# A change to a kernel

A Trainium2 kernel in Tile. Each change is traced through the code before it is run; then its result is given, and at the end why.

## The inputs

From the reference program:

~~~python
kernel_name = 'mk_recurrent_d2_jaxref_r8_d9c046'
~~~

The reference program's inputs, by name, type and shape:

~~~text
L0_attn_x: float32 [4, 1024, 128]
L0_attn_Wq: float32 [128, 128]
L0_attn_bq: float32 [128]
L0_attn_Wk: float32 [128, 128]
L0_attn_bk: float32 [128]
L0_attn_Wv: float32 [128, 128]
L0_attn_bv: float32 [128]
L0_attn_Wo: float32 [128, 128]
L0_attn_bo: float32 [128]
L0_attn_rel_table: float32 [255, 8]
L0_ffn_gate_w: float32 [128, 8]
L0_ffn_gate_b: float32 [8]
L0_ffn_expert_w: float32 [8, 128, 128]
L0_ffn_expert_b: float32 [8, 128]
L1_attn_Wq: float32 [128, 128]
L1_attn_Wk: float32 [128, 128]
L1_attn_Wv: float32 [128, 128]
L1_attn_Wo: float32 [128, 128]
L1_attn_lq1: float32 [8]
L1_attn_lk1: float32 [8]
L1_attn_lq2: float32 [8]
L1_attn_lk2: float32 [8]
L1_ffn_router_w: float32 [8, 128]
L1_ffn_w1: float32 [8, 256, 128]
L1_ffn_b1: float32 [8, 256]
L1_ffn_w2: float32 [8, 128, 256]
L1_ffn_b2: float32 [8, 128]
~~~

## The kernel

This version passes the check below. Parts that the changes do not touch are left out, as marked.

~~~python
import math
from contextlib import ExitStack
import concourse.bass as bass
import concourse.tile as tile
from concourse import mybir
from concourse._compat import with_exitstack
from concourse.masks import make_identity
# ... lines 8 to 13 stand in the diff
P = 128
NB = 4
NT = 8
S = NT * P
NH = 16
HD = 8
HG = 4
NG = NH // HG
NQ = 4
NE = 8
FF = 256
EPS = 1e-5
LAMBDA_INIT = 0.8 - 0.6 * math.exp(-0.3 * 6)
FMAX = 3.4028234663852886e38
FLOOR = -3.4028232635611926e38
MASK = -3.0e38
GW = 512
BW = 3 * P
# ... lines 32 to 37 stand in the diff
    nc = tc.nc
    keep = ctx.enter_context(tc.tile_pool(name="keep", bufs=1))
    kept = ctx.enter_context(tc.tile_pool(name="kept", bufs=1, space=bass.MemoryType.DRAM))
    x1d = [kept.tile([P, NT, P], F32, tag=f"x1d{b}", name=f"x1d{b}") for b in range(NB)]
    g1d = [kept.tile([P, NT, P], F32, tag=f"g1d{b}", name=f"g1d{b}") for b in range(NB)]
    flag = keep.tile([1, 1], I32, tag="flag", name="flag")
    with ExitStack() as inner:
# ... lines 45 to 49 left out
def both_layers(ctx, tc, a, out, x1d, g1d, flag):
    nc = tc.nc
    const = ctx.enter_context(tc.tile_pool(name="const", bufs=1))
    one = ctx.enter_context(tc.tile_pool(name="one", bufs=1))
    two = ctx.enter_context(tc.tile_pool(name="two", bufs=2))
    three = ctx.enter_context(tc.tile_pool(name="three", bufs=3))
    four = ctx.enter_context(tc.tile_pool(name="four", bufs=4))
    six = ctx.enter_context(tc.tile_pool(name="six", bufs=6))
    dram = ctx.enter_context(tc.tile_pool(name="dram", bufs=2, space=bass.MemoryType.DRAM))
    dconst = ctx.enter_context(tc.tile_pool(name="dconst", bufs=1, space=bass.MemoryType.DRAM))
    ps_t = ctx.enter_context(tc.tile_pool(name="ps_t", bufs=2, space=bass.MemoryType.PSUM))
# ... lines 61 to 63 left out
    def bank():
        return ps_m.tile([P, 512], F32, tag="bank", name="bank")
    def small(shape, tag, dtype=F32):
        return two.tile(shape, dtype, tag=tag, name=tag)
    def big(name, shape=(P, NT, P), dtype=F32):
        return four.tile(list(shape), dtype, tag="big", name=name)
    def over(t, shape):
        return t.unsqueeze(2).to_broadcast(shape)
# ... lines 72 to 75 left out
    def load(shape, tag, src, pool=None):
# ... lines 77 to 79 left out
    def transposed(dst, srcs, act=False):
        for k in range(0, len(srcs), 4):
            part = srcs[k : k + 4]
            ps = bank()
            for m, src in enumerate(part):
                nc.tensor.transpose(ps[:, m * P : (m + 1) * P], src, ident)
            (nc.scalar.copy if act else nc.vector.tensor_copy)(
                dst[:, k : k + len(part), :],
                ps[:, : len(part) * P].rearrange("p (m f) -> p m f", f=P),
            )
# ... lines 90 to 95 left out
    tables = []
    for lo, n, at in ((127, 128, 0), (0, 127, 128)):
        src = a["L0_attn_rel_table"][lo : lo + n, :]
# ... lines 99 to 102 left out
        nat = two.tile([P, 4, P], F32, tag="part", name="wnat")
# ... lines 104 to 123 left out
    nc.gpsimd.iota(
        order,
        pattern=[[1, NE]],
        base=-NE,
        channel_multiplier=0,
        allow_small_or_imprecise_dtypes=True,
    )
    def triangle(tag, pattern, channel):
        wide = one.tile([P, P], F32, tag="wide", name="wide")
        nc.gpsimd.memset(wide, 0.0)
        nc.gpsimd.affine_select(
            out=wide,
            in_=wide,
            compare_op=ALU.is_ge,
            fill=MASK,
            base=0,
            pattern=[[pattern, P]],
            channel_multiplier=channel,
        )
        t = const.tile([P, P], BF16, tag=tag, name=tag)
        nc.vector.tensor_copy(t, wide)
# ... lines 145 to 156 stand in the diff
            in_=flip,
            compare_op=ALU.not_equal,
            fill=1.0,
            base=-(P - 1),
            pattern=[[1, P]],
            channel_multiplier=1,
        )
        ps = bank()
        for n, at, nat in tables:
            rep = one.tile([n, NH, HD], F32, tag=f"relrep{at}", name="relrep")
            nc.vector.tensor_copy(rep, nat.unsqueeze(1).to_broadcast([n, NH, HD]))
            nc.tensor.matmul(
                ps[:, at : at + n],
                lhsT=rep.rearrange("p h d -> p (h d)"),
                rhs=flip[:n, P - n :],
# ... lines 172 to 177 left out
        nc.vector.tensor_tensor(bias_r, bk, rel[:, 254:255], ALU.add)
    def position_pieces():
        own = one.tile([NS, 3], F32, tag="own", name="own")
        nc.vector.tensor_reduce(
            own, ident[:NS, :NS].rearrange("p (s y d) -> p y s d", s=3, y=3), AX.XY, ALU.add
        )
        diff = one.tile([NS, 256], F32, tag="diff", name="diff")
        nc.vector.tensor_scalar(diff, rel[:NS, :], rel[:NS, 0:1], None, ALU.subtract)
        for y in range(3):
            piece = three.tile([NS, 256], BF16, tag="fpiece", name="fpiece")
            nc.vector.tensor_copy(piece, diff)
            if y < 2:
                nc.vector.tensor_tensor(diff, diff, piece, ALU.subtract)
            if y == 0:
                nc.vector.tensor_scalar(fs, piece, own[:, 0:1], None, ALU.mult)
            else:
                nc.vector.scalar_tensor_tensor(
                    fs, piece, own[:, y : y + 1], fs, ALU.mult, ALU.add
# ... lines 196 to 206 stand in the diff
        nc.sync.dma_start(
            nat[:, 0:2, :], a["L1_ffn_w1"][e].rearrange("(c p) h -> p c h", p=P)
        )
        nc.sync.dma_start(nat[:, 2:4, :], a["L1_ffn_w2"][e].rearrange("h (c f) -> h c f", f=P))
    def turn_expert(e):
        nat = raw.pop(e)
# ... lines 213 to 226 stand in the diff
            prod = small([P, HD], "lprod")
            nc.vector.tensor_tensor(prod, lv[2 * k], lv[2 * k + 1], ALU.mult)
            nc.vector.tensor_reduce(dots[:, k : k + 1], prod, AX.X, ALU.add)
        ex = one.tile([P, 2], F32, tag="lexp", name="lexp")
        nc.scalar.activation(ex, dots, AF.Exp)
        nc.vector.tensor_tensor(lam, ex[:, 0:1], ex[:, 1:2], ALU.subtract)
        nc.vector.tensor_scalar(lam, lam, LAMBDA_INIT, None, ALU.add)
    stacks = []
# ... lines 235 to 241 stand in the diff
    for m in range(2):
        t = const.tile([P, HG, GW], F32, tag=f"pos{m}", name=f"pos{m}")
        pos_tiles.append(t)
    skews = []
    for m in range(3):
        t = dconst.tile([P, HG, GW], F32, tag=f"skew{m}", name=f"skew{m}")
# ... lines 248 to 254 stand in the diff
        if clock[0] is None or n == 0:
            f()
        else:
            todo.setdefault(clock[0] + n, []).append(f)
    def constant_parts():
        row = big("row", (NR - NS, S), BF16)
        nc.vector.memset(row, 1.0)
        for pair in stacks:
            for t in pair:
                full = [NR - NS, HG, S]
                nc.scalar.dma_start(t[NS:NR], row.unsqueeze(1).to_broadcast(full))
        for t in pos_tiles:
# ... lines 267 to 272 stand in the diff
    class Sequence:
        def __init__(self, layer, b):
            self.layer, self.b, self.projected = layer, b, {}
    class Step:
        def __init__(self, q, g, t):
            self.q, self.g, self.t = q, g, t
            n = NT if q.layer == 0 else 2 * t + 2
# ... lines 280 to 283 left out
            self.pos, self.sp, self.mx = {}, {}, None
# ... lines 285 to 294 left out
    def inverse_root(r, v, n, pool=nc.gpsimd):
        pool.tensor_scalar(v, v, 1.0 / n, EPS, ALU.mult, ALU.add)
        n = v.shape[1]
        finite = one.tile([P, 64], F32, tag="finite", name="finite")[:, :n]
        pool.tensor_scalar(finite, v, FMAX, None, ALU.is_le)
        pool.tensor_scalar(v, v, FMAX, None, ALU.min)
        half = one.tile([P, 64], I32, tag="halved", name="halved")[:, :n]
        t = one.tile([P, 64], F32, tag="newton", name="newton")[:, :n]
        def guess():
            nc.vector.tensor_scalar(half, v.bitcast(I32), 1, None, ALU.logical_shift_right)
            nc.vector.tensor_scalar(
                r.bitcast(I32), half, -1.0, float(0x5F3759DF), ALU.mult, ALU.add
            )
        def refine():
            for _ in range(3):
                pool.tensor_tensor(t, r, r, ALU.mult)
                pool.tensor_tensor(t, t, v, ALU.mult)
                pool.tensor_scalar(t, t, -0.5, 1.5, ALU.mult, ALU.add)
                pool.tensor_tensor(r, r, t, ALU.mult)
            pool.tensor_tensor(r, r, finite, ALU.mult)
        after(1, guess)
        after(2, refine)
    def layernorm(q, square=nc.gpsimd):
        x, full = q.x, [P, NT, P]
        mean, var, rstd = (small([P, NT], t) for t in ("mean", "var", "rstd"))
        q.xn = xn = big("xn")
        sq = big("sq")
        def centre():
            nc.vector.tensor_scalar(mean, mean, 1.0 / P, None, ALU.mult)
            nc.vector.tensor_tensor(xn, x, over(mean, full), ALU.subtract)
        nc.vector.tensor_reduce(mean, x, AX.X, ALU.add)
        after(1, centre)
        after(2, lambda: square.tensor_tensor(sq, xn, xn, ALU.mult))
# ... lines 328 to 333 stand in the diff
        half = range(4 * k, 4 * k + 4)
        transposed(q.xnT[:, 4 * k : 4 * k + 4, :], [q.xn[:, n, :] for n in half])
    def project(q, which, k):
        wt = layers[q.layer]
        flat = q.xnT.rearrange("p n t -> p (n t)")
        if k == 0:
            dsts = [big("QT" if which == 0 else "KT", (P, S))]
            if q.layer == 0 and which == 1:
                dsts.append(big("KR", (P, S)))
            q.projected[which] = dsts
        dsts = q.projected[which]
        cols = slice(k * 512, (k + 1) * 512)
        ps = bank()
        nc.tensor.matmul(ps, lhsT=wt[:, which, :], rhs=flat[:, cols], start=True, stop=True)
        if which == 0 and q.layer == 0:
            nc.vector.tensor_scalar(dsts[0][:, cols], ps, bq, HD**-0.5, ALU.add, ALU.mult)
        elif which == 0:
# ... lines 351 to 356 left out
    def values_of(q, blocks):
        wide, n = (HD + 1, NH) if q.layer == 0 else (2 * HD + 1, NH // 2)
# ... lines 359 to 363 left out
        ps = bank()
# ... lines 365 to 372 left out
        for m, k in enumerate(blocks):
            part = ps[:, m * VW : m * VW + P].rearrange("p (h d) -> p h d", h=n)
            dst = q.va[:, k, :, 1:]
            if q.layer == 0:
                bias = bv.rearrange("p (h d) -> p h d", h=n)
# ... lines 378 to 381 left out
        dst = q.lg[:, blocks[0] : blocks[-1] + 1, :]
        if q.layer == 0:
            full = [P, len(blocks), NE]
# ... lines 385 to 394 left out
    def split(q, which, engines=((nc.gpsimd.tensor_copy, nc.gpsimd),) * 2, width=S):
        if which == 0:
            q.qd = dram.tile([NH * QP * HD, S], BF16, tag="qd", name="qd")
            work = [(q.projected[0][0], q.qd, QP)]
        else:
# ... lines 400 to 403 left out
            work = [(x, d, 3) for x, d in zip(q.projected[1], q.kd)]
        slot, pace = 0, 2 - q.layer
        for (x, d, n), (copy, engine) in zip(work, engines):
            if q.layer == 1:
                after(slot, lambda x=x: sizes(q, which, x))
            view = d.rearrange("(h y d) t -> h y d t", y=n, d=HD)
            for lo in range(0, S, width):
                cols = slice(lo, lo + width)
                state = {"src": x[:, cols]}
                def piece(y, view=view[..., cols], n=n, state=state, copy=copy):
                    t = four.tile([P, S], BF16, tag="piece", name=f"piece{y}")
                    state["piece"] = t = t[:, :width]
                    copy(t, state["src"])
                    def store():
                        for at in range(y, n, 3):
                            nc.sync.dma_start(view[:, at], t)
                    after(2, store)
                def remainder(state=state, engine=engine):
                    if "rest" not in state:
                        state["rest"] = big("rest", (P, S))[:, :width]
                    engine.tensor_tensor(state["rest"], state["src"], state["piece"], ALU.subtract)
                    state["src"] = state["rest"]
                for y in range(3):
                    after(slot, lambda y=y, f=piece: f(y))
                    slot += pace
                    if y < 2:
                        after(slot, remainder)
                        slot += pace
# ... lines 432 to 438 stand in the diff
            lambda: nc.vector.tensor_tensor(at, lg, over(mx, full), ALU.is_equal),
            lambda: nc.vector.tensor_tensor(at, at, orders, ALU.mult),
            lambda: nc.vector.tensor_reduce(first, at, AX.X, ALU.min),
            lambda: nc.vector.tensor_tensor(hot, orders, over(first, full), ALU.is_equal),
        ]
        return mx, hot, work
    def route(q):
        full = [P, NT, NE]
        lg = q.lg
# ... lines 448 to 456 stand in the diff
                lambda: nc.vector.scalar_tensor_tensor(
                    rest, hot1, -FMAX, rest, ALU.mult, ALU.add
                ),
                *more,
                lambda: nc.vector.tensor_tensor(p2, m2, m1, ALU.subtract),
                lambda: nc.scalar.activation(p2, p2, AF.Exp),
# ... lines 463 to 474 stand in the diff
        ps = bank()
        for m in range(4):
            nc.tensor.transpose(ps[:NE, m * P : (m + 1) * P], q.w[:, 4 * k + m, :], ident)
        nc.vector.tensor_copy(q.wT[:, k * 512 : (k + 1) * 512], ps[:NE, :])
    def expert_bias(q, k):
        if k == 0:
            q.g = two.tile([P, NT, P], F32, tag="g", name="g")
        ps = bank()
# ... lines 483 to 494 left out
    def experts0(q, n, k):
        ps = bank()
        nc.tensor.matmul(
            ps,
            lhsT=q.xnT[:, n, :],
# ... lines 500 to 503 left out
        part = two.tile([P, 4, P], F32, tag="part", name="part")
        nc.vector.tensor_tensor(
            part,
            ps.rearrange("p (e f) -> p e f", f=P),
            over(q.w[:, n, 4 * k : 4 * k + 4], [P, 4, P]),
            ALU.mult,
        )
        def add():
            nc.gpsimd.tensor_tensor(part[:, 0:2], part[:, 0:2], part[:, 2:4], ALU.add)
# ... lines 513 to 563 stand in the diff
        after(1, lambda: nc.gpsimd.tensor_tensor(t, t, q.g, ALU.mult))
        after(2, lambda: nc.gpsimd.tensor_tensor(q.g, q.g, t, ALU.add))
        if q.layer == 1:
            after(5, lambda: nc.sync.dma_start(g1d[q.b], q.g))
    def load_keys(q, g):
        q.ks[g] = turn("ks", stacks)
        n = 0
        for t, d in zip(q.ks[g], q.kd):
            view = d.rearrange("(h r) t -> r h t", r=3 * HD)[:, g * HG : (g + 1) * HG, :]
            for s in range(3):
                after(n, lambda t=t, s=s, v=view: nc.sync.dma_start(t[24 * s : 24 * s + 24], v))
                n += 1
    def load_queries(st):
        q, g, t = st.q, st.g, st.t
        st.qs = six.tile([NR, HG, 2 * P], BF16, tag="qs", name="qs")
        view = q.qd.rearrange("(h r) t -> r h t", r=QP * HD)
        def rows(s):
# ... lines 581 to 588 left out
    def position_rows(st, m, k):
        if k == 0:
            st.pos[m] = two.tile([P, HG, BW], F32, tag="rows", name="rows")
        rows = st.pos[m]
        ps = bank()
# ... lines 594 to 606 left out
        skew = turn("skew", skews)
        st.pos[m] = (skew, rows)
# ... lines 609 to 617 left out
        skew, rows = st.pos[m]
        pos = turn("pos", pos_tiles)
        at, c0, n = (0, P, 2 * P) if i == 0 else (P, 0, 2 * P) if i == NT - 1 else (0, 0, BW)
# ... lines 621 to 634 left out
        st.pos[m] = pos
# ... lines 636 to 664 left out
    def score(ps, st, m, j, keys, lo, hi, start=True, stop=True):
# ... lines 666 to 675 left out
            st.sp[m] = four.tile([P, HG * BW + P], F32, tag="sp", name="sp")
        ps = ps_s.tile([P, 512], F32, tag="s", name="s")
# ... lines 678 to 690 left out
        ps = ps_s.tile([P, 512], F32, tag="s", name="s")
        at = 0
        for keys, run in zip(st.q.ks[st.g], runs):
# ... lines 694 to 706 left out
    def causal1(st, m, heads, lo, wide, slot, n):
        (keys,) = st.q.ks[st.g][:1]
        diagonal = lo + wide == n
        w = wide * P
        ps = ps_s.tile([P, 512], F32, tag="s", name="s")
# ... lines 712 to 714 left out
        for k, j in enumerate(heads):
            last = wide == 1 and j == heads[-1]
# ... lines 717 to 739 left out
        nc.scalar.activation(cols, cols, AF.Identity, bias=st.nm[:, m, j : j + 1])
    def split_maxima(st):
        st.m3 = four.tile([P, 2, 3, HG], BF16, tag="m3", name="m3")
        rest = four.tile([P, 2, HG], F32, tag="mrest", name="mrest")
        src = st.nm
        for y in range(3):
            nc.vector.tensor_copy(st.m3[:, :, y, :], src)
            if y < 2:
                nc.vector.tensor_tensor(rest, src, st.m3[:, :, y, :], ALU.subtract)
                src = rest
    def spread_maxima(st):
        ps = ps_s.tile([P, 512], F32, tag="s", name="turned_m")
        for m in range(2):
            nc.tensor.matmul(
                ps[: 3 * HG, m * P : (m + 1) * P],
# ... lines 755 to 759 left out
        mt = small([3 * HG, 2 * P], "mt", BF16)
        nc.vector.tensor_copy(mt, ps[: 3 * HG, : 2 * P])
        nc.sync.dma_start(st.qs[NS:NR], mt)
    def turned_scores(st, jb):
        q, t = st.q, st.t
        keys = q.ks[st.g]
        ps = ps_t.tile([P, HG, 2 * P], F32, tag="st", name="st")
        skip = P if q.layer and jb == 2 * t + 1 else 0
# ... lines 768 to 774 stand in the diff
            )
        m = jb - 2 * t
        for j in range(HG):
            if q.layer and m < 0:
                direct(j, 0, 0, 2)
            elif q.layer and j % 2 == 0:
                pair = (j, j + 1)
                for h in pair:
# ... lines 783 to 785 left out
                for h in pair:
                    direct(h, 0, m, m + 1, False, h == pair[1])
            if q.layer:
                continue
            away = [jb - 2 * t, jb - 2 * t - 1]
# ... lines 791 to 820 left out
        st.os = two.tile([P, 2 * P], F32, tag="os", name="os")
        nc.vector.tensor_copy(st.os, o_ps[:, : 2 * P])
    def finish_step(st):
# ... lines 824 to 826 left out
        ps = ps_s.tile([P, 512], F32, tag="s", name="turned")
# ... lines 828 to 831 left out
        rows = ps[:, : 2 * P].rearrange("p (m j w) -> p m j w", m=2, w=32)
# ... lines 833 to 845 left out
        both = small([P, 2, HG, 2 * HD], "both")
# ... lines 847 to 852 left out
        halves = both.rearrange("p m (h two) d -> p m h two d", two=2)
# ... lines 854 to 861 left out
        after(1, first_less_second)
    def norm_heads(q, groups, engine=nc.gpsimd):
        lo, n = groups[0] * 32, len(groups) * HG // 2
        rows = q.o[:, :, lo : lo + 16 * n].rearrange("p i (h d) -> p i h d", d=2 * HD)
        full = [P, NT, n, 2 * HD]
        sq = big("sq1")[:, :, : 16 * n].rearrange("p i (h d) -> p i h d", d=2 * HD)
        engine.tensor_tensor(sq, rows, rows, ALU.mult)
        ms, rms = (small([P, NT * NH // 2], t)[:, : NT * n] for t in ("ms", "rms"))
        by_head = [t.rearrange("p (i h) -> p i h", h=n) for t in (ms, rms)]
        many = by_head[1].unsqueeze(3).to_broadcast(full)
        after(2, lambda: nc.vector.tensor_reduce(by_head[0], sq, AX.X, ALU.add))
        after(3, lambda: inverse_root(rms, ms, 2 * HD, engine))
        after(6, lambda: engine.tensor_scalar(rms, rms, 1.0 - LAMBDA_INIT, None, ALU.mult))
        after(7, lambda: nc.vector.tensor_tensor(rows, rows, many, ALU.mult))
    def turn_o(q, k):
        if k == 0:
            q.oT = big("oT")
            q.xr = big("xr")
            nc.sync.dma_start(q.xr, source(q))
        half = range(4 * k, 4 * k + 4)
        transposed(q.oT[:, 4 * k : 4 * k + 4, :], [q.o[:, n, :] for n in half])
    def output(q, k):
        ps = bank()
        for m in range(4):
# ... lines 886 to 892 left out
        half = slice(4 * k, 4 * k + 4)
        s = two.tile([P, 4, P], F32, tag="part", name="s_sb")
        part = ps.rearrange("p (m f) -> p m f", f=P)
        if q.layer == 0:
            nc.vector.tensor_tensor(s, part, bo.unsqueeze(1).to_broadcast([P, 4, P]), ALU.add)
        else:
            nc.vector.tensor_tensor(s, part, q.g[:, half, :], ALU.mult)
        def residual():
            engine = nc.vector if q is seqs[-1] else nc.gpsimd
            if q.layer == 0:
                engine.tensor_tensor(s, s, q.g[:, half, :], ALU.mult)
            engine.tensor_tensor(s, s, q.xr[:, half, :], ALU.add)
        def store():
            if q.layer == 0:
                nc.sync.dma_start(x1d[q.b][:, half, :], s)
            else:
                to = out[q.b, k * 512 : (k + 1) * 512, :]
                nc.sync.dma_start(to.rearrange("(n p) d -> p n d", p=P), s)
        after(1, residual)
        after(3, store)
# ... lines 913 to 919 stand in the diff
                st = Step(q, g, t)
                steps.append(st)
                begin.append(len(slots))
                slots += [(st, jb) for jb in st.blocks]
        q.last = len(slots)
    early = []
    def at(slot, f, where=None):
        slot = math.floor(slot)
        if slot < 0:
            early.append((slot, len(early), f))
        else:
            (todo if where is None else where).setdefault(slot, []).append(f)
    LEAD = {0: 5, 1: 7}
    RATE = {0: 2.0, 1: 2.0}
    due = float(len(slots))
    job_slots = []
    for n in reversed(range(len(steps))):
        st = steps[n]
# ... lines 938 to 943 left out
    for n, jobs, times in reversed(job_slots):
        st = steps[n]
        q = st.q
        first = times[0]
# ... lines 948 to 962 left out
        for m, end in ((0, times[cut - 1]), (1, times[-1])):
            at(end + 1, lambda st=st, m=m: maxima(st, m))
            if q.layer == 0:
                for j in range(HG):
                    at(end + 1 + j, lambda st=st, m=m, j=j: lower(st, m, j))
        at(times[-1] + 1, lambda st=st: split_maxima(st))
        s = math.floor(times[-1]) + 3
        at(s, lambda st=st: spread_maxima(st), urgent)
    def prepare(q):
        work = [(lambda: load_x(q), False), (lambda: layernorm(q), False)]
        work += [(lambda k=k: transpose_xn(q, k), True) for k in range(2)]
        for which in range(2):
            work += [(lambda w=which, k=k: project(q, w, k), True) for k in range(2)]
            work.append((lambda w=which: split(q, w), False))
        for blocks in (range(0, 3), range(3, 6), range(6, 8)):
            work.append((lambda blocks=blocks: values_of(q, blocks), True))
        return work
    def gates(q):
        work = [(lambda: route(q), False)]
        work += [(lambda k=k: turn_route(q, k), True) for k in range(2)]
        work += [(lambda k=k: expert_bias(q, k), True) for k in range(2)]
        if q.layer == 0:
# ... lines 985 to 996 stand in the diff
        n = sum(uses for _, uses in work)
        k = 0
        places = []
        for f, uses in work:
            s = free[min(len(free) * k // n, len(free) - 1)]
            at(s, f)
            places.append(s)
            if uses:
                taken.add(s)
                k += 1
        return places
    load_x(seqs[0])
    position_table()
    layernorm(seqs[0], nc.vector)
    first = prepare(seqs[0])
    for f, _ in first[2:6]:
        f()
    on_two = (nc.scalar.copy, nc.vector)
    split(seqs[0], 0, (on_two,), S // 2)
    for f, _ in first[7:9]:
        f()
    position_pieces()
    constant_parts()
# ... lines 1020 to 1031 stand in the diff
        elif q.layer:
            at(q.last + 3, lambda q=q: norm_heads(q, range(NG)))
# ... lines 1034 to 1039 stand in the diff
            banked = [(f, True) for f in work]
            turned, queries, keys, values = banked[2:4], work[4:7], work[7:10], banked[10:]
            queries = [(queries[0], True), (queries[1], True), (queries[2], False)]
            keys = [(keys[0], True), (keys[1], True), (keys[2], False)]
            if q.layer == 0:
# ... lines 1045 to 1061 stand in the diff
            if k == 2:
                extra.append((layer1_smalls, True))
            for s, e in zip(spread_over(q.first + 20, q.last, extra), some):
                at(s - 5, lambda e=e: load_expert(e))
    for _, _, f in sorted(early, key=lambda x: x[:2]):
        f()
    with tc.manual_schedule():
        last = None
        s = 0
        while s < len(slots) or any(k >= s for k in todo) or last:
            clock[0] = s
            ready = None
            if s < len(slots):
                st, jb = slots[s]
                ready = (st, jb, *turned_scores(st, jb))
            search = searches.get(s, [])
            half = (len(search) + 1) // 2
            for f in search[:half] + urgent.get(s, []):
                f()
            if last:
                weigh(*last)
                st, jb = last[:2]
# ... lines 1084 to 1086 left out
            last = ready
# ... lines 1088 to 1091 left out
    ps = bank()
# ... lines 1093 to 1097 left out
def guarded_layer1(ctx, tc, a, out, x1d, g1d):
    nc = tc.nc
    one = ctx.enter_context(tc.tile_pool(name="g_one", bufs=1))
    two = ctx.enter_context(tc.tile_pool(name="g_two", bufs=2))
# ... lines 1102 to 1105 left out
    def bank():
        return ps_1.tile([P, 512], F32, tag="g_bank", name="g_bank")
    def keep(shape, tag):
        return one.tile(shape, F32, tag="g_" + tag, name="g_" + tag)
    def pair(shape, tag):
        return two.tile(shape, F32, tag="g_" + tag, name="g_" + tag)
    def over(t, shape):
        return t.unsqueeze(2).to_broadcast(shape)
# ... lines 1114 to 1117 left out
    def transposed(dst, srcs):
        for k in range(0, len(srcs), 4):
            part = srcs[k : k + 4]
            ps = bank()
            for m, src in enumerate(part):
                nc.tensor.transpose(ps[:, m * P : (m + 1) * P], src, ident)
            nc.vector.tensor_copy(
                dst[:, k : k + len(part), :],
                ps[:, : len(part) * P].rearrange("p (m f) -> p m f", f=P),
            )
# ... lines 1128 to 1134 left out
        both = pair([P, 2, HD], "lv")
        for m, name in enumerate((u, v)):
            nc.sync.dma_start(both[:, m, :], a["L1_attn_" + name].partition_broadcast(P))
        prod = pair([P, HD], "lprod")
# ... lines 1139 to 1146 left out
        full = [P, NT, P]
# ... lines 1148 to 1154 left out
        xn = keep(full, "xn")
        nc.vector.tensor_tensor(xn, x, over(mean, full), ALU.subtract)
        sq = keep(full, "sq")
# ... lines 1158 to 1160 left out
        nc.scalar.activation(var, var, AF.Sqrt, bias=eps, scale=1.0 / P)
        rstd = pair([P, NT], "rstd")
        nc.vector.reciprocal(rstd, var)
        nc.vector.tensor_tensor(xn, xn, over(rstd, full), ALU.mult)
        xnT = keep(full, "xnT")
# ... lines 1166 to 1168 left out
        for m, dst in ((0, QT), (1, KT)):
# ... lines 1170 to 1266 left out
        rows = o_all.rearrange("p i h d -> p (i h) d")
        n = NT * NH // 2
        wide = [P, n, 2 * HD]
        nc.gpsimd.tensor_tensor(sq.rearrange("p i (h d) -> p (i h) d", d=2 * HD), rows, rows, ALU.mult)
        ms = pair([P, n], "ms")
# ... lines 1272 to 1274 left out
        nc.scalar.activation(ms, ms, AF.Sqrt, bias=eps, scale=1.0 / (2 * HD))
# ... lines 1276 to 1320 left out
    (shape, dtype), = _OUTS
# ... lines 1322 to 1328 left out
~~~

## The check

Each version is built for the chip and then run in the instruction-level simulator with its race detector on. The run must end, and the outputs must be finite and agree with the reference within bounds. A version can fail by a data race, a semaphore race, a deadlock, NaN or inf, wrong values, a read of memory that it has not written, or a refusal by the build. The simulator fills memory that was never written with NaN and refuses most reads of bytes that still belong to an earlier tile. Tile gives a tile its slot at its first write; tiles of one tag take their slots in the order in which the code first writes them, while other ready work may be reordered; a deadlock over slots is found when the kernel is built.

## Change 1, to the kernel above

~~~diff
--- before.py
+++ after.py
@@ -8,6 +8,7 @@
 F32 = mybir.dt.float32
 BF16 = mybir.dt.bfloat16
 I32 = mybir.dt.int32
+U32 = mybir.dt.uint32
 AF = mybir.ActivationFunctionType
 ALU = mybir.AluOpType
 AX = mybir.AxisListType
@@ -32,6 +33,9 @@
 NS = 72
 NR = 75
 VW = P + NE
+PT = 2 * NT + NE - 1
+TRASH = PT * P
+WR = 4 * P + 2
 QP = 5
 @with_exitstack
 def tile_two_layers(ctx: ExitStack, tc: tile.TileContext, a: dict, out: bass.AP):
@@ -145,12 +149,40 @@
         return t
     mask_q = triangle("mask_q", -1, 1)
     mask_k = triangle("mask_k", 1, -1)
+    onesb = const.tile([P, P], BF16, tag="onesb", name="onesb")
+    nc.gpsimd.memset(onesb, 1.0)
+    before = const.tile([P, P], BF16, tag="before", name="before")
+    up_to = const.tile([P, NE, NE], F32, tag="up_to", name="up_to")
+    nc.gpsimd.memset(up_to, 1.0)
+    tiles_at = const.tile([P, PT], F32, tag="tiles_at", name="tiles_at")
+    own_row = const.tile([P, 1], F32, tag="own_row", name="own_row")
+    for t, pattern, step in ((tiles_at, [[1, PT]], 0), (own_row, [[0, 1]], 1)):
+        nc.gpsimd.iota(
+            t,
+            pattern=pattern,
+            base=0,
+            channel_multiplier=step,
+            allow_small_or_imprecise_dtypes=True,
+        )
+    for t, src, pattern, channel, base in (
+        (before, onesb, [[1, P]], -1, -1),
+        (up_to, up_to, [[1, NE], [-1, NE]], 0, 0),
+    ):
+        nc.gpsimd.affine_select(
+            out=t,
+            in_=src,
+            compare_op=ALU.is_ge,
+            fill=0.0,
+            base=base,
+            pattern=pattern,
+            channel_multiplier=channel,
+        )
     rel = const.tile([P, 256], F32, tag="rel", name="rel")
     bias_l = const.tile([P, 1], F32, tag="bias_l", name="bias_l")
     bias_r = const.tile([P, 1], F32, tag="bias_r", name="bias_r")
     fs = const.tile([NS, 256], BF16, tag="fs", name="fs")
     def position_table():
-        flip = const.tile([P, P], F32, tag="flip", name="flip")
+        flip = one.tile([P, P], F32, tag="wide", name="flip")
         nc.gpsimd.memset(flip, 0.0)
         nc.gpsimd.affine_select(
             out=flip,
@@ -196,11 +228,9 @@
                 )
     b1n = load([2 * NE, P], "b1n", a["L1_ffn_b1"].rearrange("e (c p) -> (e c) p", p=P), one)
     rn = load([NE, P], "rn", a["L1_ffn_router_w"], one)
-    b1t = const.tile([P, 2 * NE], F32, tag="b1t", name="b1t")
     lam = const.tile([P, 1], F32, tag="lam", name="lam")
     lv = [spread(f"L1_attn_{v}", HD) for v in ("lq1", "lk1", "lq2", "lk2")]
-    w1d = dconst.tile([P, 2 * NE, P], F32, tag="w1d", name="w1d")
-    w2d = dconst.tile([P, 2 * NE, P], F32, tag="w2d", name="w2d")
+    wd = dconst.tile([NE * P, WR], F32, tag="wd", name="wd")
     raw = {}
     def load_expert(e):
         raw[e] = nat = one.tile([P, 4, P], F32, tag="wn", name="w1n")
@@ -213,14 +243,16 @@
         t = two.tile([P, 4, P], F32, tag="part", name="w1t")
         transposed(t, [nat[:, m, :] for m in range(4)])
         def store():
-            nc.sync.dma_start(w1d[:, 2 * e : 2 * e + 2, :], t[:, 0:2, :])
-            nc.sync.dma_start(w2d[:, 2 * e : 2 * e + 2, :], t[:, 2:4, :])
+            nc.sync.dma_start(wd[e * P : (e + 1) * P, : 4 * P], t.rearrange("p m f -> p (m f)"))
         after(1, store)
     def layer1_smalls():
         ps = bank()
         nc.tensor.transpose(ps[:, : 2 * NE], b1n, ident[: 2 * NE, : 2 * NE])
         nc.tensor.transpose(ps[:, 32 : 32 + NE], rn, ident[:NE, :NE])
+        b1t = one.tile([P, 2 * NE], F32, tag="b1t", name="b1t")
         nc.vector.tensor_copy(b1t, ps[:, : 2 * NE])
+        b1d = wd.rearrange("(e p) w -> p e w", p=P)[:, :, 4 * P :]
+        after(1, lambda: nc.sync.dma_start(b1d, b1t.rearrange("p (e c) -> p e c", c=2)))
         nc.vector.tensor_copy(wvs[1][:, P:], ps[:, 32 : 32 + NE])
         dots = one.tile([P, 2], F32, tag="dots", name="dots")
         for k in range(2):
@@ -235,7 +267,7 @@
     for m in range(2):
         pair = []
         for side in "lr":
-            t = const.tile([NR, HG, S], BF16, tag=f"ks{side}{m}", name=f"ks{side}{m}")
+            t = const.tile([P, HG, S], BF16, tag=f"ks{side}{m}", name=f"ks{side}{m}")
             pair.append(t)
         stacks.append(pair)
     pos_tiles = []
@@ -248,7 +280,16 @@
         skews.append(t)
     o_ps = ps_o.tile([P, 512], F32, tag="o", name="o")
     nc.vector.memset(o_ps, 0.0)
-    turns = {"ks": 0, "pos": 0, "skew": 0}
+    turns = {"ks": 0, "pos": 0, "skew": 0, "weights": 0, "picked": 0}
+    xnd = [dconst.tile([S, P], F32, tag=f"xnd{m}", name=f"xnd{m}") for m in range(2)]
+    xsd = [dconst.tile([TRASH + P, P], F32, tag=f"xsd{m}", name=f"xsd{m}") for m in range(2)]
+    ysd = [dconst.tile([TRASH + P, P], F32, tag=f"ysd{m}", name=f"ysd{m}") for m in range(2)]
+    spare = [t.rearrange("p h v -> p (h v)") for t in pos_tiles]
+    spare += [stacks[m][1].rearrange("p h t -> p (h t)").bitcast(F32) for m in range(2)]
+    weight_tiles = [t[:, m * WR : (m + 1) * WR] for m in range(3) for t in spare]
+    picked_tiles = [
+        t[:, 3 * WR + m * P : 3 * WR + (m + 1) * P] for m in range(3) for t in spare
+    ]
     todo, urgent, searches, taken = {}, {}, {}, set()
     clock = [None]
     def after(n, f):
@@ -267,6 +308,12 @@
             nc.gpsimd.memset(t[:, :, BW:], 0.0)
         for t in skews:
             nc.scalar.dma_start(t[:, :, 0:P], pos_tiles[0][:, :, BW:])
+    def zero_pairs():
+        zero = pos_tiles[0][:, 0:1, BW:].to_broadcast([P, PT + 1, P])
+        for t in xsd:
+            nc.scalar.dma_start(t.rearrange("(n p) d -> p n d", p=P), zero)
+        for t in ysd:
+            nc.scalar.dma_start(t[TRASH:], pos_tiles[0][:, 0, BW:])
     def turn(what, tiles):
         turns[what] += 1
         return tiles[(turns[what] - 1) % len(tiles)]
@@ -328,6 +375,9 @@
         after(5, lambda: nc.vector.tensor_reduce(var, sq, AX.X, ALU.add))
         after(6, lambda: inverse_root(rstd, var, P))
         after(10, lambda: nc.vector.tensor_tensor(xn, xn, over(rstd, full), ALU.mult))
+        if q.layer == 1:
+            q.xnd = xnd[q.b % 2].rearrange("(n p) d -> p n d", p=P)
+            after(11, lambda: nc.sync.dma_start(q.xnd, xn))
     def transpose_xn(q, k):
         if k == 0:
             q.xnT = two.tile([P, NT, P], F32, tag="xnT", name="xnT")
@@ -432,7 +482,7 @@
     def first_max(lg, tag):
         full = [P, NT, NE]
         mx, first = small([P, NT], tag + "mx"), small([P, NT], tag + "first")
-        at, hot = small(full, tag + "at"), small(full, tag + "hot")
+        at, hot = one.tile(full, F32, tag="r_at", name="r_at"), small(full, tag + "hot")
         orders = order.unsqueeze(1).to_broadcast(full)
         work = [
             lambda: nc.vector.tensor_reduce(mx, lg, AX.X, ALU.max),
@@ -448,9 +498,9 @@
         m1, hot1, work = first_max(lg, "r1")
         q.w = hot1
         if q.layer == 1:
-            rest = small(full, "rest8")
+            rest = one.tile(full, F32, tag="rest8", name="rest8")
             m2, hot2, more = first_max(rest, "r2")
-            p1, p2 = small([P, NT], "p1"), small([P, NT], "p2")
+            q.p1, q.p2 = p1, p2 = small([P, NT], "p1"), small([P, NT], "p2")
             work += [
                 lambda: nc.vector.tensor_scalar(rest, hot1, -1.0, 1.0, ALU.mult, ALU.add),
                 lambda: nc.vector.tensor_tensor(rest, rest, lg, ALU.mult),
@@ -463,12 +513,80 @@
                 lambda: nc.vector.tensor_scalar(p1, p2, 1.0, None, ALU.add),
                 lambda: nc.vector.reciprocal(p1, p1),
                 lambda: nc.vector.tensor_tensor(p2, p2, p1, ALU.mult),
+                *pair_rows(q, hot1, hot2),
                 lambda: nc.vector.tensor_tensor(hot1, hot1, over(p1, full), ALU.mult),
                 lambda: nc.vector.tensor_tensor(hot2, hot2, over(p2, full), ALU.mult),
                 lambda: nc.vector.tensor_tensor(hot1, hot1, hot2, ALU.add),
             ]
         for n, f in enumerate(work):
             after(n, f)
+    def pair_rows(q, hot1, hot2):
+        full = [P, NT, NE]
+        tiny = lambda shape, tag, dtype=F32: one.tile(shape, dtype, tag=tag, name=tag)
+        both = tiny([P, NT + 1, NE], "r_both", BF16)
+        count, tiles, less = tiny([P, NE], "r_n"), tiny([P, NE], "r_tiles", I32), tiny([P, NE], "r_less")
+        end, prod, row = tiny([P, NE], "r_end"), tiny(full, "r_at"), tiny(full, "rest8")
+        sums = tiny([P, NT], "r_sum")
+        where, which = tiny([P, PT, NE], "r_where", BF16), tiny([P, PT], "r_which")
+        q.rows = [small([P, NT], f"rows{m}", U32) for m in range(2)]
+        q.weight_rows = small([P, PT], "wrows", U32)
+        ahead = []
+        def counted():
+            ps = bank()
+            ahead.append(ps[:, : (NT + 1) * NE].rearrange("p (n e) -> p n e", e=NE))
+            nc.tensor.matmul(
+                ps[:, : (NT + 1) * NE],
+                lhsT=before,
+                rhs=both.rearrange("p n e -> p (n e)"),
+                start=True,
+                stop=False,
+            )
+            for n in range(NT):
+                nc.tensor.matmul(
+                    ahead[0][:, n + 1 :, :],
+                    lhsT=onesb,
+                    rhs=both[:, n : n + 1, :].to_broadcast([P, NT - n, NE]),
+                    start=False,
+                    stop=(n == NT - 1),
+                )
+            nc.vector.tensor_scalar(tiles, ahead[0][:, NT, :], P - 1.0, None, ALU.add)
+            nc.vector.tensor_copy(row, ahead[0][:, :NT, :])
+        many = [P, PT, NE]
+        work = [
+            lambda: nc.gpsimd.memset(both[:, NT, :], 0.0),
+            lambda: nc.vector.tensor_tensor(both[:, :NT, :], hot1, hot2, ALU.add),
+            counted,
+            lambda: nc.vector.tensor_scalar(tiles, tiles, 7, None, ALU.logical_shift_right),
+            lambda: nc.vector.tensor_copy(count, tiles),
+            lambda: nc.vector.tensor_tensor(
+                prod, up_to, count.unsqueeze(1).to_broadcast(full), ALU.mult
+            ),
+            lambda: nc.vector.tensor_reduce(end, prod, AX.X, ALU.add),
+            lambda: nc.vector.tensor_scalar(less, count, -1.0, -float(PT), ALU.mult, ALU.add),
+            lambda: nc.vector.tensor_tensor(less, less, end, ALU.add),
+            lambda: nc.vector.scalar_tensor_tensor(
+                row, less.unsqueeze(1).to_broadcast(full), float(P), row, ALU.mult, ALU.add
+            ),
+        ]
+        for hot, rows in zip((hot1, hot2), q.rows):
+            work += [
+                lambda hot=hot: nc.vector.tensor_tensor(prod, hot, row, ALU.mult),
+                lambda: nc.vector.tensor_reduce(sums, prod, AX.X, ALU.add),
+                lambda rows=rows: nc.vector.tensor_scalar(
+                    rows, sums, float(TRASH), None, ALU.add
+                ),
+            ]
+        return work + [
+            lambda: nc.vector.tensor_tensor(
+                where,
+                tiles_at.unsqueeze(2).to_broadcast(many),
+                end.unsqueeze(1).to_broadcast(many),
+                ALU.is_ge,
+            ),
+            lambda: nc.vector.tensor_reduce(which, where, AX.X, ALU.add),
+            lambda: nc.vector.tensor_scalar(which, which, NE - 1.0, float(P), ALU.min, ALU.mult),
+            lambda: nc.vector.tensor_scalar(q.weight_rows, which, own_row, None, ALU.add),
+        ]
     def turn_route(q, k):
         if k == 0:
             q.wT = one.tile([NE, S], F32, tag="wT", name="wT")
@@ -513,51 +631,81 @@
             for m in range(2):
                 nc.gpsimd.tensor_tensor(q.g[:, n, :], q.g[:, n, :], part[:, m], ALU.add)
         after(1, add)
-    def expert_tables():
-        w1t = pos_tiles[0].rearrange("p h (c f) -> p (h c) f", f=P)
-        w2t = pos_tiles[1].rearrange("p h (c f) -> p (h c) f", f=P)
-        nc.sync.dma_start(w1t, w1d)
-        nc.sync.dma_start(w2t, w2d)
-        return w1t, w2t
-    def hidden(q, half, e):
-        w1t, _ = q.tables
-        ps = ps_t.tile([P, 2, 512], F32, tag="st", name="hid_ps")
-        h = four.tile([P, 2, 512], F32, tag="sp", name="hid")
-        for c in range(2):
-            nc.tensor.matmul(
-                ps[:, c, :],
-                lhsT=w1t[:, 2 * e + c, :],
-                rhs=q.xnT[:, 4 * half : 4 * half + 4, :].rearrange("p n t -> p (n t)"),
-                start=True,
-                stop=True,
-            )
-        for c in range(2):
-            nc.scalar.activation(
-                h[:, c, :], ps[:, c, :], AF.Gelu, bias=b1t[:, 2 * e + c : 2 * e + c + 1]
-            )
-        q.hid[half, e] = h
-    def experts1(q, half, e):
-        _, w2t = q.tables
-        h = q.hid.pop((half, e))
+    def gather(dst, src, rows):
+        nc.gpsimd.indirect_dma_start(
+            out=dst,
+            out_offset=None,
+            in_=src,
+            in_offset=bass.IndirectOffsetOnAxis(ap=rows, axis=0),
+            bounds_check=src.shape[0] - 1,
+            oob_is_err=False,
+        )
+    def load_tokens(q, k):
+        q.again = one.tile([P, 4, P], F32, tag="wn", name="again")
+        nc.sync.dma_start(q.again, q.xnd[:, 4 * k : 4 * k + 4, :])
+    def sort_tokens(q, n, m):
+        to = xsd[q.b % 2]
+        nc.gpsimd.indirect_dma_start(
+            out=to,
+            out_offset=bass.IndirectOffsetOnAxis(ap=q.rows[m][:, n : n + 1], axis=0),
+            in_=q.again[:, n % 4, :],
+            in_offset=None,
+            bounds_check=to.shape[0] - 1,
+            oob_is_err=False,
+        )
+    def tiles_of(k):
+        return range(4 * k, min(4 * k + 4, PT))
+    def load_weights(q, n):
+        q.weights[n] = turn("weights", weight_tiles)
+        gather(q.weights[n], wd, q.weight_rows[:, n : n + 1])
+    def load_pairs(q, k):
+        q.pairs[k] = two.tile([P, 8, P], F32, tag="rows", name="pairs")
+        view = xsd[q.b % 2].rearrange("(n p) d -> p n d", p=P)
+        nc.sync.dma_start(q.pairs[k][:, 0:4, :], view[:, 4 * k : 4 * k + 4, :])
+    def turn_pairs(q, k):
+        t = q.pairs[k]
+        n = len(tiles_of(k))
+        transposed(t[:, 4 : 4 + n, :], [t[:, m, :] for m in range(n)])
+    def hidden(q, k):
+        x = q.pairs.pop(k)
+        ps = ps_t.tile([P, 4, 2, P], F32, tag="st", name="hid_ps")
+        q.hid[k] = h = four.tile([P, 4, 2, P], F32, tag="sp", name="hid")
+        for m, n in enumerate(tiles_of(k)):
+            for c in range(2):
+                nc.tensor.matmul(
+                    ps[:, m, c, :],
+                    lhsT=q.weights[n][:, c * P : (c + 1) * P],
+                    rhs=x[:, 4 + m, :],
+                    start=True,
+                    stop=True,
+                )
+        for m, n in enumerate(tiles_of(k)):
+            for c in range(2):
+                bias = q.weights[n][:, 4 * P + c : 4 * P + c + 1]
+                nc.scalar.activation(h[:, m, c, :], ps[:, m, c, :], AF.Gelu, bias=bias)
+    def results(q, k):
+        h = q.hid.pop(k)
         ps = bank()
-        for m in range(4):
+        n = len(tiles_of(k))
+        for m, at in enumerate(tiles_of(k)):
             for c in range(2):
                 nc.tensor.matmul(
                     ps[:, m * P : (m + 1) * P],
-                    lhsT=h[:, c, m * P : (m + 1) * P],
-                    rhs=w2t[:, 2 * e + c, :],
+                    lhsT=h[:, m, c, :],
+                    rhs=q.weights[at][:, (2 + c) * P : (3 + c) * P],
                     start=(c == 0),
                     stop=(c == 1),
                 )
-        part = two.tile([P, 4, P], F32, tag="part", name="part")
-        nc.vector.tensor_tensor(
-            part,
-            ps.rearrange("p (m f) -> p m f", f=P),
-            q.w[:, 4 * half : 4 * half + 4, e : e + 1].to_broadcast([P, 4, P]),
-            ALU.mult,
-        )
-        acc = q.g[:, 4 * half : 4 * half + 4, :]
-        after(1, lambda: nc.gpsimd.tensor_tensor(acc, acc, part, ALU.add))
+        y = two.tile([P, 4, P], F32, tag="part", name="y_sb")
+        nc.vector.tensor_copy(y[:, :n, :], ps[:, : n * P].rearrange("p (m f) -> p m f", f=P))
+        view = ysd[q.b % 2].rearrange("(n p) d -> p n d", p=P)
+        after(1, lambda: nc.sync.dma_start(view[:, 4 * k : 4 * k + n, :], y[:, :n, :]))
+    def pick(q, n, m):
+        y = turn("picked", picked_tiles)
+        gather(y, ysd[q.b % 2], q.rows[m][:, n : n + 1])
+        p = (q.p1, q.p2)[m][:, n : n + 1]
+        g = q.g[:, n, :]
+        after(2, lambda: nc.vector.scalar_tensor_tensor(g, y, p, g, ALU.mult, ALU.add))
     def gate(q):
         t = big("tanh")
         nc.scalar.activation(t, q.g, AF.Tanh, scale=0.5)
@@ -768,7 +916,7 @@
         def direct(j, side, lo, hi, start=True, stop=True):
             nc.tensor.matmul(
                 ps[:, j, lo * P : hi * P],
-                lhsT=keys[side][:, j, jb * P : (jb + 1) * P],
+                lhsT=keys[side][:NR, j, jb * P : (jb + 1) * P],
                 rhs=st.qs[:, j, lo * P : hi * P],
                 start=start,
                 stop=stop,
@@ -913,7 +1061,7 @@
     seqs = [Sequence(layer, b) for layer in range(2) for b in range(NB)]
     steps, begin, slots = [], [], []
     for q in seqs:
-        q.ks, q.hid = {}, {}
+        q.ks, q.hid, q.pairs, q.weights = {}, {}, {}, {}
         q.first = len(slots)
         for g in range(NG):
             for t in range(NQ):
@@ -985,12 +1133,6 @@
             work += [
                 (lambda n=n, k=k: experts0(q, n, k), True) for n in range(NT) for k in range(2)
             ]
-        else:
-            for half in range(2):
-                for e0 in range(0, NE, 4):
-                    some = range(e0, e0 + 4)
-                    work.append((lambda h=half, s=some: [hidden(q, h, e) for e in s], False))
-                    work += [(lambda h=half, e=e: experts1(q, h, e), True) for e in some]
         return work + [(lambda: gate(q), False)]
     def spread_over(lo, hi, work):
         free = [s for s in range(lo, hi) if s not in taken]
@@ -1020,12 +1162,8 @@
     split(seqs[0], 1, ((nc.gpsimd.tensor_copy, nc.gpsimd), on_two))
     for f, _ in first[10:]:
         f()
-    big_tables = []
+    zero_pairs()
     for k, q in enumerate(seqs):
-        if q.layer == 1:
-            if q.b == 0:
-                at(q.first, lambda: big_tables.append(expert_tables()))
-            at(q.first + 1, lambda q=q: setattr(q, "tables", big_tables[0]))
         if q is seqs[-1]:
             at(q.last - 16, lambda q=q: norm_heads(q, range(NG - 1)))
             at(q.last + 3, lambda q=q: norm_heads(q, [NG - 1], nc.vector))
@@ -1034,6 +1172,31 @@
         tail = [(lambda q=q, m=m: turn_o(q, m), True) for m in range(2)]
         tail += [(lambda q=q, m=m: output(q, m), True) for m in range(2)]
         spread_over(q.last + (11 if q.layer else 9), q.last + (20 if q.layer else 28), tail)
+    def sorted_experts(q):
+        first = q.first
+        for k in range(2):
+            at(first - 14 + 8 * k, lambda k=k: load_tokens(q, k))
+            for n in range(8):
+                slot = first - 11 + 8 * k + n
+                at(slot, lambda n=4 * k + n // 2, m=n % 2: sort_tokens(q, n, m))
+        for n in range(PT):
+            at(first + 4 + n + 10 * (n // 8), lambda n=n: load_weights(q, n))
+        places = []
+        for r in range(3):
+            start = first + 8 + 18 * r
+            pair = [k for k in (2 * r, 2 * r + 1)]
+            for m, k in enumerate(pair):
+                at(start + m, lambda k=k: load_pairs(q, k))
+            places += spread_over(
+                start + 4, start + 9, [(lambda k=k: turn_pairs(q, k), True) for k in pair]
+            )
+            at(start + 9, lambda pair=pair: [hidden(q, k) for k in pair])
+            spread_over(
+                start + 11, start + 17, [(lambda k=k: results(q, k), True) for k in pair]
+            )
+        for n in range(2 * NT):
+            at(first + 65 + n, lambda n=n: pick(q, n // 2, n % 2))
+        at(first + 65 + 2 * NT + 3, lambda: gate(q))
     for k, q in enumerate(seqs):
         if k + 1 < len(seqs):
             work = [f for f, _ in prepare(seqs[k + 1])]
@@ -1045,17 +1208,25 @@
                 at(q.first + 24, work[0])
                 at(q.first + 28, work[1])
                 spread_over(q.first + 43, q.first + 54, turned + keys)
+                if seqs[k + 1].layer:
+                    spread_over(q.first + 54, q.first + 66, values)
                 spread_over(q.first + 76, q.first + 84, queries)
-                spread_over(q.first + 54, q.last - 24, values)
+                if not seqs[k + 1].layer:
+                    spread_over(q.first + 54, q.last - 24, values)
             else:
-                at(q.first + 6, work[0])
-                at(q.first + 13, work[1])
-                spread_over(q.first + 25, q.last - 30, turned + keys + queries + values)
+                at(q.first, work[0])
+                at(q.first + 6, work[1])
+                spread_over(q.first + 18, q.first + 44, turned + values + keys + queries)
         work = gates(q)
-        at(q.first - (24 if q.layer else 12) if k else 2, work[0][0])
-        end = q.last - 14 if q is seqs[-1] else q.last - 4
-        spread_over(q.first + (4 if k else 8), end, work[1:-1])
-        at(end + 7, work[-1][0])
+        if q.layer:
+            at(q.first - 40, work[0][0])
+            sorted_experts(q)
+            spread_over(q.first + 1, q.first + 20, work[1:-1])
+        else:
+            at(q.first - 12 if k else 2, work[0][0])
+            end = q.last - 4
+            spread_over(q.first + (4 if k else 8), end, work[1:-1])
+            at(end + 7, work[-1][0])
         if 1 <= k < NB:
             some = range(3 * k - 3, min(3 * k, NE))
             extra = [(lambda e=e: turn_expert(e), True) for e in some]
~~~

### Trace

**Step 1. The hunks, in order.**
- Constants: U32, PT = 2·8+8−1 = 23, TRASH = 23·128 = 2944, WR = 514.
- New constants `onesb`, `before`, `up_to`, `tiles_at`, `own_row`; `flip` moves to tag "wide" of `one`.
- `b1t` moves to `one`; `w1d`/`w2d` become `wd` [1024, 514], with the biases in columns 512 and 513.
- `stacks` tiles grow from 75 to 128 partitions; `direct` slices `[:NR]`.
- New DRAM `xnd`, `xsd`, `ysd`; weight and picked buffers lie over `pos_tiles` and the right `stacks`.
- `zero_pairs` fills `xsd` and the last rows of `ysd`.
- `layernorm` stores `xn` to `xnd` in layer 1.
- `first_max`/`route`: `r_at` and `rest8` become one-slot tags; `pair_rows` is spliced into the work list.
- `hidden`, `experts1` and the tables give way to gather, scatter, `load_pairs`, `results`, `pick`.
- Scheduling: `sorted_experts`, new slots for `prepare` and `gates`, `route` at `q.first - 40`.

**Step 2. Constants.** `before` keeps col − row − 1 ≥ 0, so as lhsT it counts strictly earlier partitions. `up_to` keeps i ≥ j, so the reduction over j gives inclusive tile ends. `flip` is first written in `position_table`, after both `triangle` copies have read "wide". These close.

**Step 3. `wd`.** Expert e writes rows 128e to 128e+127, columns 0 to 511; `b1d` writes columns 512 and 513 of the same rows. A gathered row is 514 floats. `hidden` reads columns 0:128 and 128:256 as w1 and 512+c as bias; `results` reads 256:384 and 384:512 as w2. That is the order of the m axis in `t`. Layout closes.

**Step 4. Buffers over old tiles.** Each spare tile holds 2048 floats: `pos` is 4·512, and right `ks` is 4·1024 bf16 bitcast. Three weights take 1542 and three picked rows 384, giving 1926, which fits. `load_keys` zips `q.ks[g]` with `q.kd`; layer 1 appends no KR, so it writes no right stack. Weight loads start at first+4, after layer 0's slots. Reads in `score` and `causal1` stand in left-out lines and are not judged.

**Step 5. Weight rotation.** `load_weights` n runs at first+4+n+10·(n//8): n=0 at +4, n=7 at +11, n=8 at +22, n=12 at +26, n=16 at +40, n=22 at +46. Round 0 uses tiles 0 to 7, `hidden` at +17, `results` in +19 to +24. With 12 buffers n=12 takes tile 0's at +26, after its last use. Round 1 needs tiles 8 to 15: the last is loaded at +29, `hidden` is at +35. n=20 takes tile 8's buffer at +44, when results in +37 to +42 are over. Round 2 has `hidden` at +53. No overwrite is early here.

**Step 6. Counting arithmetic.** The first matmul has start=True over 9·8 = 72 columns. For n=0, columns 1 to 8 get the sum of tile 0; n=3, columns 4 to 8; n=7, column 8 alone. Width NT−n matches each time. Column 8 of `both` is zeroed, so it ends as the total. The row is (end−count−23)·128 + position, and adding 2944 cancels the −23·128. Values are right.

**Step 7. One-slot tags.** `r_at` serves r1, r2 and `prod`; their uses follow each other in the work list. `row` takes `rest8` in `counted`, after r2 has read `rest`. No deadlock shows.

**Step 8. When are the row indices written?** `route` starts at first−40 and runs item n with `after(n, f)`, that is at slot first−40+n. The list is:
- 0–4: the five lambdas of r1's `first_max`.
- 5, 6, 7: `rest` made, multiplied, masked by −FMAX.
- 8–12: `*more`, five lambdas.
- 13 to 17: p2 subtract, Exp, p1 add, reciprocal, p2 multiply.
- 18 to 27: ten items of `pair_rows`, memset to `row`.
- 28, 29, 30: product, sum, `rows` for m=0.
- 31, 32, 33: the same for m=1.
- 34 to 37: `where` to `q.weight_rows`.
- 38 to 40: the three products and sums on `hot1` and `hot2`.

So `q.rows[0]` is written at first−40+30 = first−10, `q.rows[1]` at first−7, and `q.weight_rows` at first−3. The last is ahead of the first gather at first+4.

**Step 9. When are they read?** `slot = first - 11 + 8 * k + n`, with `n=4 * k + n // 2, m=n % 2`.
- k=0, n=0: first−11, token tile 0, m=0. The write of `rows[0]` is at first−10, one slot later.
- k=0, n=1: first−10, m=1. The write of `rows[1]` is at first−7.
- k=0, n=3: first−8, m=1, still ahead of first−7.
- k=0, n=4: first−7, m=0, written by then. k=1, n=7: first+4, fine.

Does anything else place the first read later? `at` only floors the slot and appends to `todo`; both `route` and `sort_tokens` use it with the same `q.first`. For the first sequence of layer 1, q.first is 4·128 = 512: `route` at 472, first scatter at 501, `rows[0]` at 502. The loop sets `clock[0] = s` each trip. The lines draining `todo` are left out; under the plain slot order the scatter at 501 is emitted first.

**Step 10. Does Tile mend this?** Dependencies are drawn from accesses already traced. `q.rows` is a fresh `small` tile from the `route` call, a name that exists at 501, so there is no Python error. But at the scatter nothing has written it, so no read-after-write edge can be drawn; the later write could only be ordered behind the read. The tile gets a slot only at first write. The offsets of `indirect_dma_start` are therefore taken from bytes nobody wrote.

**Step 11. Remaining places.** `load_tokens` at first−14 reads `xnd`, stored 17 slots into the previous layer 1 sequence or 39 into the last layer 0 one: ordered. `results` writes all 23 tiles of `ysd` and `zero_pairs` fills the trash rows, so `pick` at first+65 reads written rows. Picks end at +80, `gate` is at +84.

**Step 12. Weighing.** The early read is fixed by the slot numbers, on every layer 1 sequence and first at slot 501. Its likely form is a refused read of an unwritten tile; a builder complaint about a tile without a slot is the nearest alternative, and wrong rows in the output would come only later. The forecast is failure by a read of `q.rows` before its first write.

Verdict before the run: it reads memory that it has not written, or goes out of bounds (chance of passing: 10 in 100).

### Result

The version read memory that it had not written, or went out of bounds.

~~~text
RuntimeError: Attempt to read data for sbuf tensor rows0_15269 (id: 1539) accessed memory that's uninitialized
~~~

## Trying a fix

Steps 8 to 10 found it: `rows0_15269` is `q.rows[0]`, read uninitialized at first−11, written at first−10. A repair must have both indices written before they are read, here by writing them earlier. Likewise `load_tokens` replaces `q.again` at first−6, while sorts of token tile 3 at first−5 and first−4 still need the old half.

~~~diff
--- before.py
+++ after.py
@@ -1176,5 +1176,5 @@
         first = q.first
         for k in range(2):
-            at(first - 14 + 8 * k, lambda k=k: load_tokens(q, k))
+            at(first - 12 + 8 * k, lambda k=k: load_tokens(q, k))
             for n in range(8):
                 slot = first - 11 + 8 * k + n
@@ -1220,5 +1220,5 @@
         work = gates(q)
         if q.layer:
-            at(q.first - 40, work[0][0])
+            at(q.first - 45, work[0][0])
             sorted_experts(q)
             spread_over(q.first + 1, q.first + 20, work[1:-1])
~~~

The indices are now written at first−15 and first−12, before reads at first−11 and first−10. The second token load falls at first−4, appended after the last sort of the first half. Between layer 1 sequences `values_of` ends near first−50, so `route` at first−45 likely still finds `lg` complete. No tile is added. Left-out score reads over the reused right stacks, or a late `lg` copy, remain the risks. Chance of passing: 72 in 100.

The patched version passed the check.

The run confirms that both index writes at first−15 and first−12 come early enough; the patched version was not run on a chip. The earlier `route` cures the reported fault. The later `load_tokens` mends the rebinding of `q.again`, though no run tested either hunk alone. It gives up lead: each token load now starts one slot before its first sort, where three stood. The forecast's "likely still finds `lg` complete" guessed at left-out lines of `values_of`.

## Why change 1 failed

The deciding rule is that an index tile is written before it is read in emission order; it comes from the code and the message. Before the change `route` began at `q.first - 24` and its 21 items ended at first−4, while the jobs that used its weights were spread from `q.first + 4`.

The second rule is that a job which looks up a shared attribute when it runs gets the latest binding. Tile orders accesses to the tile it is given and cannot tell that `q.again` names the other half.

A chip would be harmed, by the code: the scatter would take whatever the bytes hold as row numbers, and `oob_is_err=False` would raise nothing. That is not run.

The trace in hindsight. Steps 8 and 9 decided it, and both hold.

Step 11 took up `load_tokens` but asked only whether `xnd` was stored in time. It omitted the rebinding of `q.again`, through which the last two sorts of the first half would send tokens of tile 7 as tile 3. The run of the failing version stopped at the unwritten index, so it did not show this second fault. The patched version lacks it: the reload at first−4 is appended after the last sort of the first half. That the jobs of one slot run in the order in which they were appended rests on the left-out draining of `todo`.

Steps 9 and 10 rested on the left-out draining of `todo`, which the message supports; step 4's claim on `q.kd` rests partly on left-out lines and stays open.

To carry over. When a change hands one work list's results to another through fixed slot numbers, count the list item by item to the slot of the write and compare it with the earliest read. Check also that a shared attribute such as `q.again` is not rebound before its last scheduled user.
